# A change to a kernel

A Trainium2 kernel in raw Bass. Each change is traced through the code before it is run; then its result is given, and at the end why.

## The inputs

From the reference program:

~~~python
kernel_name = 'mk_sandwich_d1_jaxref_r4_55cc02'
~~~

The reference program's inputs, by name, type and shape:

~~~text
L0_attn_query: float32 [2, 2048, 256]
L0_attn_key_param: float32 [1, 32, 256]
L0_attn_Wq: float32 [256, 256]
L0_attn_bq: float32 [256]
L0_attn_Wk: float32 [256, 256]
L0_attn_bk: float32 [256]
L0_attn_Wv: float32 [256, 256]
L0_attn_bv: float32 [256]
L0_attn_Wo: float32 [256, 256]
L0_attn_bo: float32 [256]
L0_ffn_slot_query: float32 [1, 16, 256]
L0_ffn_d_Wq: float32 [256, 256]
L0_ffn_d_Wk: float32 [256, 256]
L0_ffn_d_Wv: float32 [256, 256]
L0_ffn_d_Wo: float32 [256, 256]
L0_ffn_d_bq: float32 [256]
L0_ffn_d_bk: float32 [256]
L0_ffn_d_bv: float32 [256]
L0_ffn_d_bo: float32 [256]
L0_ffn_c_Wq: float32 [256, 256]
L0_ffn_c_Wk: float32 [256, 256]
L0_ffn_c_Wv: float32 [256, 256]
L0_ffn_c_Wo: float32 [256, 256]
L0_ffn_c_bq: float32 [256]
L0_ffn_c_bk: float32 [256]
L0_ffn_c_bv: float32 [256]
L0_ffn_c_bo: float32 [256]
L0_ffn_e_ln_g: float32 [16, 256]
L0_ffn_e_ln_b: float32 [16, 256]
L0_ffn_e_W1: float32 [16, 256, 1024]
L0_ffn_e_b1: float32 [16, 1024]
L0_ffn_e_Wg: float32 [16, 256, 1024]
L0_ffn_e_bg: float32 [16, 1024]
L0_ffn_e_W2: float32 [16, 1024, 256]
L0_ffn_e_b2: float32 [16, 256]
~~~

## The kernel

This version passes the check below. Parts that the changes do not touch are left out, as marked.

~~~python
from contextlib import ExitStack
import concourse.bass as bass
from concourse import mybir
ALU = mybir.AluOpType
ACT = mybir.ActivationFunctionType
F32 = mybir.dt.float32
BF16 = mybir.dt.bfloat16
I32 = mybir.dt.int32
AX_X = mybir.AxisListType.X
P = 128
D = 256
C = D // P
NB, L = 2, 2048
NH, DH = 16, 16
NS = 32
NE, FF = 16, 1024
J = FF // P
TG = 4
# ... lines 19 to 27 left out
CO = 4
SCALE = DH ** -0.5
def build(nc, A, out):
    with ExitStack() as ctx:
        def sb(name, shape, dt=F32):
            return ctx.enter_context(nc.sbuf_tensor(name, shape, dt))
        def sem(name):
            return ctx.enter_context(nc.semaphore(name))
        bank = [ctx.enter_context(nc.psum_tensor(f"bank{i}", [P, 512], F32)) for i in range(8)]
        x = sb("x", [P, NB * KT, D])
# ... lines 38 to 42 left out
        yn = work[:, 4096:8192].rearrange("p (t d) -> p t d", d=D)
# ... lines 44 to 58 left out
        aWq, aWk, aWv, dWq, dWk = (
            work[:, 512 * i:512 * i + 512].rearrange("p (c d) -> p c d", c=C) for i in range(5))
        kp = work[0:NS, 2560:2816]
        b2 = work[0:NE, 2816:3072]
        aWo = sb("aWo", [P, C, D])
        sq = sb("sq", [NE, D])
        cWo = aWo
        def fold(at, n, parts=P):
            return work[0:parts, 4096 + at:4096 + at + n]
        aWqT = fold(0, 512).rearrange("p (m c q) -> p m c q", m=2, c=C)
        dWkT = fold(512, 512).rearrange("p (m c q) -> p m c q", m=2, c=C)
        bdK = fold(1024, 512).rearrange("p (m h s) -> p m h s", m=2, h=8)
        bdQ = fold(2048, 256).rearrange("p (m h s) -> p m h s", m=2, h=8)
# ... lines 72 to 78 stand in the diff
        ident = sb("ident", [P, P])
        mask = sb("mask", [P, 8])
        masks = sb("masks", [P, 8])
        sel = sb("sel", [P, NE])
        ones3 = sb("ones3", [3, P], BF16)
        mhalf = sb("mhalf", [P, TG])
        tiny = sb("tiny", [P, 1])
        rk = sb("rk", [P, TOP])
        sel32 = sb("sel32", [P, 32])
# ... lines 88 to 96 stand in the diff
        Wd = sb("Wd", [P, C, D])
        vrep = sb("vrep", [P, NH, DH])
        jmask = sb("jmask", [P, 4])
        ab3 = sb("ab3", [3, D], BF16)
        cbo = sb("cbo", [P, D])
        stats = sb("stats", [P, 3, TG, 6])
        mv = sb("mv", [P, 3, TG, 2])
        veps = sb("veps", [P, 3, TG])
        rstd = sb("rstd", [P, 3, TG])
        shift = sb("shift", [P, 3, TG])
        xin = sb("xin", [P, TG, D])
        y = sb("y", [P, TG, D])
# ... lines 109 to 114 stand in the diff
        exc = sb("exc", [P, HR])
        rcnt = sb("rcnt", [P, HR])
        tauf = sb("tauf", [P, HR])
        tot = sb("tot", [P, 2, GB + 1])
        ahead = sb("ahead", [P, NG + 1])
# ... lines 120 to 135 left out
        abo = Wz[:, 0, 0:D]
        cWk = Wz[:, 1, :].rearrange("p (c d) -> p c d", c=C)
# ... lines 138 to 145 left out
        lng = xin[0:NE, 0, :]
        lnb = xin[0:NE, 1, :]
        dbo = xin[0:NE, 2, :]
        b1 = xin[:, 3, 0:P]
        bg = xin[:, 3, P:2 * P]
# ... lines 151 to 162 left out
        ug = xin[:, 0:3, :].rearrange("p q (j x) -> p q j x", x=32)
        hcol = top[:, :, :].rearrange("p r k -> p (r k)")[:, 0:192].rearrange("p (q c x) -> p q c x", q=EB, c=C)
        spare = above[:, :].bitcast(F32)
        ugT = (over(512, 512), y[:, 1:3, :].rearrange("p q n -> p (q n)"), Wz[:, 0, :])
# ... lines 167 to 185 left out
        csum = work[:, 7232:7296]
        crs = work[:, 7296:7360]
        vmean = work[:, 7360:7362]
        xs = A['L0_attn_query'].rearrange("b (p j) d -> p b j d", p=P)
        xt = A['L0_attn_query'].rearrange("b (t p) d -> p (b t) d", p=P)
# ... lines 191 to 196 stand in the diff
        q_in = sem("q_in")
        xin_in = sem("xin_in")
        x_in = sem("x_in")
        bd_ready = sem("bd_ready")
        h_ps = sem("h_ps")
        h_sb = sem("h_sb")
        consts = sem("consts")
        pe_part = sem("pe_part")
        dve_part = sem("dve_part")
# ... lines 206 to 210 left out
        rst = [sem(f"rst{k}") for k in range(3)]
        y_ready = sem("y_ready")
# ... lines 213 to 290 left out
        centred = sem("centred")
        c_out = sem("c_out")
        stored = [sem(f"stored{q}") for q in range(CO)]
        bT = bank[0:2]; bZ = bank[2:4]; bA = bank[4:6]
# ... lines 295 to 301 stand in the diff
        (S_GT, S_ZM, S_H, S_SLOT, S_T) = range(1, 6)
        MS = S_T
        NMX = 2 * GB + 2
        CP = PREP + 2 * ND - 1
        portions = [(j, 0, TG) for j in range(NG - 1)] + [(NG - 1, 0, 2), (NG - 1, 2, TG)]
        CS = PREP + 2 * MS
        LONE = NG - 3
# ... lines 309 to 328 stand in the diff
            def load(i, b):
                sp.dma_start(xin[:, :, :], xs[:, b, bass.ds(i * TG - b * KT, TG), :]).then_inc(xin_in, 16)
            load(0, 0)
            for dst, src, s in first_by_sync:
                sp.dma_start(dst, src).then_inc(s, 16)
# ... lines 334 to 341 stand in the diff
                next_load(i, 1)
            def spill(g):
                sp.wait_ge(x_new, g + 1)
                sp.dma_start(ot[:, g * TG:(g + 1) * TG, :], x[:, g * TG:(g + 1) * TG, :]).then_inc(spilled[g // 2], 16)
            def fetch(n):
# ... lines 347 to 353 left out
                if k < 2:
                    src = A[('L0_ffn_e_W1', 'L0_ffn_e_Wg')[k]].rearrange("e (p c) f -> p e c f", c=C)[:, e, :, :]
                else:
                    src = A['L0_ffn_e_W2'].rearrange("e (c j p) d -> p e c j d", c=2, p=P)[:, e, :, :, :]
                if n % R == R - 1:
                    for c in range(2):
                        dst = place_half(n, c)
                        if k < 2:
                            sp.dma_start(dst, src[:, c, :]).then_inc(e_in[n % R], 16)
                        else:
                            sp.dma_start(dst.rearrange("p (j d) -> p j d", d=D), src[:, c, :, :]).then_inc(e_in[n % R], 16)
                elif k < 2:
                    sp.dma_start(slots_of[n % R].rearrange("p (c f) -> p c f", c=C), src).then_inc(e_in[n % R], 16)
                else:
                    sp.dma_start(slots_of[n % R].rearrange("p (c j d) -> p c j d", c=2, d=D), src).then_inc(e_in[n % R], 16)
# ... lines 369 to 379 left out
            def mixer(w, name, form):
                sp.dma_start(w, A[name].rearrange(form, c=C)).then_inc(w_in3, 16)
            spill(0)
            sp.wait_ge(z_ps, NG * TG)
            sp.dma_start(abo, A['L0_attn_bo'].rearrange("(o d) -> o d", o=1).broadcast_to([P, D])).then_inc(abo_in, 16)
# ... lines 385 to 395 left out
            for dst, src in ((lng, A['L0_ffn_e_ln_g']), (lnb, A['L0_ffn_e_ln_b']),
# ... lines 397 to 401 left out
                sp.dma_start(dst, src).then_inc(w_in2, 16)
            sp.dma_start(cWq, A['L0_ffn_c_Wq'].rearrange("(p c) n -> p c n", c=C)).then_inc(q_in, 16)
# ... lines 404 to 449 left out
            sp.wait_ge(dve_part, PREP + 2 * MS)
# ... lines 451 to 484 left out
            for q in range(CO):
                sp.wait_ge(stored[q], 16 * (sum(j % CO == q for j, _, _ in portions)))
        @block.gpsimd
        def _(pool):
            pool.memset(ident[:, :], 0.0).then_inc(consts, 1)
# ... lines 490 to 516 left out
            def hold(s, value):
                pool.wait_ge(s, value)
                pool.nop(nofuse=True)
            def roots(k, i):
                if k == 2 and not (isinstance(i, int) and i == 0):
                    hold(yn_ready, i * TG)
                hold(mean[k], i * TG + TG)
# ... lines 524 to 528 left out
                pool.tensor_tensor(shift[:, k, :], shift[:, k, :], rstd[:, k, :], ALU.mult).then_inc(rst[k], 1)
            def values(g, tiles=range(TG)):
                b = g // GB
                for t in tiles:
                    if g > 0:
                        pool.wait_ge(h_ps, g * TG + (t + 1 - TG))
                    pool.tensor_tensor(bdh[:, t, :].rearrange("p (j e) -> p j e", e=DH),
                                       vrep[:, g * TG + t - b * NH, :].unsqueeze(1).broadcast_to([P, 4, DH]),
                                       jmask[:, :].unsqueeze(2).broadcast_to([P, 4, DH]),
                                       ALU.mult).then_inc(bd_ready, 1)
            def lower(i, b):
                hold(tau_ready, i + 1)
                z3 = scr[b][:, :, bass.ds(i * TG - b * KT, TG), :]
                pool.tensor_tensor(z3, z3, tauf[:, :].rearrange("p (h t) -> p h t", h=NH).unsqueeze(3)
                                   .broadcast_to([P, NH, TG, NS]), ALU.subtract).then_inc(lowered, 1)
            def subtract(i, b):
                hold(cum, i * 3 + 3)
                for u in range(2):
                    h = slice(u * NH // 2, (u + 1) * NH // 2)
                    pool.tensor_tensor(d[:, :].rearrange("p (h t s) -> p h t s", h=NH, t=TG)[:, h, :, :],
                                       scr[b][:, h, bass.ds(i * TG - b * KT, TG), :],
                                       tau[:, :].rearrange("p (h t) -> p h t", h=NH)[:, h, :].unsqueeze(3)
                                       .broadcast_to([P, NH // 2, TG, NS]), ALU.subtract).then_inc(diff, 1)
            def slot_root(b):
                pool.wait_ge(smean, 2 * b + 2)
                pool.tensor_scalar(sveps[:, :], smv[:, 1:2], EPS, None, ALU.add).then_inc(srst, 1)
                pool.wait_ge(srst, 2 * b + 1)
                pool.tensor_tensor(srstd[:, :], sveps[:, :], mhalf[0:NE, 0:1], ALU.pow).then_inc(srst, 1)
            roots(0, 0)
            roots(0, 1)
            with pool.Fori(0, GB - 1) as i:
                subtract(i, 0)
                roots(0, i + 2)
                lower(i, 0)
            subtract(GB - 1, 0)
            roots(0, GB + 1)
            lower(GB - 1, 0)
            pool.wait_ge(dve_part, PREP)
# ... lines 567 to 602 left out
            pool.wait_ge(dve_part, PREP + 2 * MS)
# ... lines 604 to 612 left out
            def weigh(j, q):
                for u in range(2):
                    pool.wait_ge(c_rs, j * 2 + (u + 1))
                    pv = prob[:, q, 2 * u:2 * u + 2, :].rearrange("p t (h e) -> p (t h) e", e=NE)
                    pool.tensor_tensor(pv, pv, crs[:, u * 32:(u + 1) * 32].unsqueeze(2).broadcast_to([P, 32, NE]), ALU.mult)\
                        .then_inc(c_prob, 1)
            def out_roots(k):
                j, lo, hi = portions[k]
                w = k % 3
                hold(c_mean, j * TG + hi)
                if k >= LONE + 3:
                    hold(c_out, k - 2)
                elif k >= 3:
                    hold(c_norm, tiles_by(k - 3))
# ... lines 627 to 637 left out
            weigh(1, 1)
            for j in range(2, NG):
                weigh(j, j % 2)
                out_roots(j - 2)
            for k in range(NG - 2, len(portions)):
# ... lines 643 to 649 stand in the diff
            def norm_y(i, guard=True, tiles=range(TG)):
                act.wait_ge(rst[0], i + 1)
# ... lines 652 to 658 stand in the diff
                    act.wait_ge(z_ps, i * TG)
                for c in range(C):
                    act.activation(yT[:, c, :], bT[c][:, :], ACT.Copy, bias=1.0).then_inc(yT_sb, 1)
            def put_scores(i, b, tiles):
                for t in tiles:
                    act.wait_ge(z_ps, i * TG + (t + 1))
                    act.activation(scr[b][:, :, bass.ds(i * TG + (t - b * KT), 1), :].rearrange("p h o s -> p (h o) s"),
                                   bZ[t % 2][:, :].rearrange("p (h s) -> p h s", h=NH), ACT.Copy).then_inc(z_sb, 1)
# ... lines 667 to 690 left out
            def take_h(n):
# ... lines 692 to 694 left out
                act.activation(hoT[:, n % 2, :, :].rearrange("p m n -> p (m n)"), psH, ACT.Copy).then_inc(h_sb, 1)
            def take_o(n):
# ... lines 697 to 700 left out
                act.activation(o[:, g % 2, n % TG, :], psO, ACT.Copy).then_inc(o_sb, 1)
            def norm_o(g, tiles=range(TG)):
                act.wait_ge(rst[1], g + 1)
                for t in tiles:
                    scaled(1, t, o[:, g % 2, t, :], o[:, g % 2, t, :]).then_inc(o_norm, 1)
            def second_norm(g):
                act.wait_ge(rst[2], g + 1)
                if g >= GB:
                    act.wait_ge(g_ps, 2 * (g - GB) + 2)
                for t in range(TG):
                    scaled(2, t, yn[:, (g % GB) * TG + t, :], x[:, g * TG + t, :]).then_inc(yn_ready, 1)
            def put_norm(g):
                act.wait_ge(ynT_ps, g + 1)
                for c in range(C):
                    act.activation(ynT[:, g, c, :], bT[c][:, :], ACT.Copy, bias=1.0).then_inc(ynT_sb, 1)
            def put_slot_scores(g):
                at = (g % GB) * GT
                for m in range(2):
                    act.wait_ge(s_ps, g * 2 + (m + 1))
                    act.activation(s_all[:, m, at:at + GT], bT[m][:, :], ACT.Copy).then_inc(s_sb, 1)
# ... lines 721 to 730 left out
                act.wait_ge(maxed, NMX + 13)
                act.activation(fade[:, :], fade[:, :], ACT.Exp).then_inc(exped, 1)
            def put_probabilities(n):
                act.wait_ge(pT_ps, n + 1)
                if n >= 2:
# ... lines 736 to 746 stand in the diff
                clamp(i)
                mark(i)
                norm_y(i + 2)
                put_scores(i + 1, 0, range(2, TG))
                put_yT(i + 2)
                put_scores(i + 2, 0, range(2))
# ... lines 753 to 755 left out
            norm_y(4)
            put_scores(3, 0, range(2, TG))
            put_yT(4)
            put_scores(4, 1, range(2))
# ... lines 760 to 762 left out
            norm_y(5)
            put_scores(4, 1, range(2, TG))
            put_yT(5)
            signs(3, 0)
            put_scores(5, 1, range(2))
# ... lines 768 to 775 left out
            norm_y(6)
            put_scores(5, 1, range(2, TG))
# ... lines 778 to 784 left out
            put_scores(6, 1, range(2))
# ... lines 786 to 793 left out
            norm_y(7, tiles=range(2))
            take_o(4)
            norm_o(0)
            put_scores(6, 1, range(2, TG))
# ... lines 798 to 904 left out
            def put_cpT(j):
                for u in range(2):
# ... lines 907 to 909 left out
                    act.activation(cpT[:, u, :], bA[u][:, :], ACT.Copy).then_inc(c_pT_sb, 1)
            def put_out(j):
                for u in range(2):
# ... lines 913 to 915 left out
                    act.activation(co[j % CO][:, 2 * u:2 * u + 2, :], bank[6 + u][:, :], ACT.Copy).then_inc(co_sb, 1)
            def apply_out(k):
                j, lo, hi = portions[k]
                act.wait_ge(c_rst, k + 1)
                for t in range(lo, hi):
                    scaled(k % 3, t, co[j % CO][:, t, :], co[j % CO][:, t, :]).then_inc(c_norm, 1)
            exps(0, 0)
            exps(1, 1)
            act.wait_ge(pe_part, CP + 6)
            act.activation(Wc[:, 1, :, :].rearrange("p c n -> p (c n)"), bank[2][:, :], ACT.Copy).then_inc(laid, 1)
# ... lines 926 to 935 left out
        def _(pe):
            def turn_y(i):
                pe.wait_ge(y_ready, i * TG + TG)
                if i > 0:
                    pe.wait_ge(yT_sb, 2 * i)
                for t in range(TG):
                    for c in range(C):
                        mm = pe.transpose(bT[c][:, t * P:(t + 1) * P], y[:, t, c::C], ident[:, :])
                mm.then_inc(yT_ps, 1)
            def scores_of(i, tiles):
                pe.wait_ge(yT_sb, i * 2 + 2)
                for t in tiles:
                    n = i * TG + t
                    if n >= 2:
                        pe.wait_ge(topped, n - 1)
                    for c in range(C):
                        mm = pe.matmul(bZ[t % 2][:, :], yT[:, c, t * P:(t + 1) * P], Wz[:, c, :],
                                       start=(c == 0), stop=(c == C - 1))
                    mm.then_inc(z_ps, 1)
# ... lines 955 to 1011 left out
            def turn_p(n):
# ... lines 1013 to 1019 left out
                ps = bZ[1] if n < 8 else bA[n % 2]
                for u in range(2):
                    for m in range(2):
                        mm = pe.transpose(ps[:, (u * 2 + m) * P:(u * 2 + m + 1) * P],
                                          s_all[:, m, (2 * k + u) * P:(2 * k + u + 1) * P], ident[:, :])
                mm.then_inc(pT_ps, 1)
            def mix_p(n):
# ... lines 1027 to 1032 left out
                for u in range(2):
                    kt = 2 * (n % (KT // 2)) + u
                    for c in range(C):
                        mm = pe.matmul((bZ[0] if n < 8 else bank[7])[:, c * 2 * P:(c + 1) * 2 * P], yn[:, kt, c::C],
# ... lines 1037 to 1039 left out
            def to_slots(b, step):
                pe.wait_ge(dve_part, PREP + b * MS + (S_GT, S_ZM, S_H, S_SLOT)[step])
                if step == 0:
                    for m in range(2):
                        for c in range(C):
                            mm = pe.matmul(bZ[0][:, m * P:(m + 1) * P], gT[:, c, m, :], dWv[:, c, m * P:(m + 1) * P],
                                           start=(c == 0), stop=(c == C - 1))
                elif step == 1:
                    if b == 0:
                        for m in range(2):
                            mm = pe.matmul(bZ[1][:, m * NE:(m + 1) * NE], zm[:, m, :], sel[:, :], start=True, stop=True)
                    else:
                        for m in range(2):
                            mm = pe.matmul(bZ[1][:, m * NE:(m + 1) * NE], za[:, m, :], sel[:, :], start=(m == 0), stop=False)
                        for m in range(2):
                            mm = pe.matmul(bZ[1][:, m * NE:(m + 1) * NE], zm[:, m, :], sel[:, :], start=False, stop=(m == 1))
                elif step == 2:
                    for m in range(2):
                        mm = pe.matmul(bZ[0][0:NE, 0:D], hT[:, m, :], dWo[:, m, :], start=(m == 0), stop=(m == 1))
                else:
                    for c in range(C):
                        pe.transpose(bZ[1][:, c * NE:(c + 1) * NE], slot[:, c::C], ident[0:NE, 0:NE])
                        mm = pe.transpose(bZ[1][:, 32 + c * NE:32 + (c + 1) * NE], hid[:, c::C], ident[0:NE, 0:NE])
                mm.then_inc(pe_part, 1)
            def keep_clock(bk, times):
                idle = chain[:, :, :].rearrange("p r k -> p (r k)")
                for _ in range(times):
                    pe.matmul(bank[bk][:, :], idle[:, 0:P], idle, start=True, stop=True)
            def sum_moved(b):
                if b == 1:
                    pe.wait_ge(h_sb, KT)
# ... lines 1071 to 1106 stand in the diff
                                   start=(c == 0), stop=(c == 1))
            mm.then_inc(pe_part, 1)
# ... lines 1109 to 1123 stand in the diff
                scores_of(i + 2, range(2))
            pe.wait_ge(dve_part, PREP)
            keep_clock(7, 10)
            sum_moved(0)
            heads_of(0, range(3))
            scores_of(5, range(2, TG))
            turn_y(6)
            heads_of(0, range(3, 5))
            scores_of(6, range(2))
            heads_of(0, range(5, TG + 2))
            heads_of(1, range(3))
            scores_of(6, range(2, TG))
            heads_of(1, range(3, 4))
            turn_y(7)
            heads_of(1, range(4, 5))
            scores_of(7, range(2))
# ... lines 1140 to 1144 left out
            scores_of(7, range(2, TG))
# ... lines 1146 to 1214 left out
            pe.wait_ge(dve_part, PREP + MS)
# ... lines 1216 to 1220 left out
            pe.wait_ge(dve_part, PREP + 2 * MS)
# ... lines 1222 to 1279 left out
            for w, at in ((cWk, 0), (cWv, 64)):
# ... lines 1281 to 1284 left out
                mm.then_inc(pe_part, 1)
            def fold_queries(b):
# ... lines 1287 to 1290 left out
                mm.then_inc(pe_part, 1)
            def fold_values(b):
                for m in range(2):
                    mm = pe.matmul(bank[(4, 3)[b]][:, m * D:(m + 1) * D], cbV[:, m, b, :, :], cWo[:, m, :], start=True, stop=True)
                mm.then_inc(pe_part, 1)
            pe.wait_ge(dve_part, CS + 1)
            fold_queries(0)
            pe.wait_ge(dve_part, CS + 2)
# ... lines 1299 to 1334 left out
            pe.wait_ge(dve_part, CS + 3)
            scores(0)
            scores(1)
            pe.wait_ge(dve_part, CS + 4)
            fold_queries(1)
            fold_values(1)
            pe.wait_ge(dve_part, CS + 5)
            for j in range(NG):
                turn_prob(j)
                if j + 2 == GB:
                    pe.wait_ge(laid, 1)
                    pe.wait_ge(dve_part, CS + 6)
# ... lines 1347 to 1351 left out
        def _(v):
            steps = [0]
            def hold(s, value):
                v.wait_ge(s, value)
                v.nop(nofuse=True)
            def own(ins, wait=True):
                steps[0] += 1
                ins.then_inc(prep, 1)
                if wait:
                    v.wait_ge(prep, steps[0])
            def split3(dst, src):
                h = aT[0:3, :, :].rearrange("p a n -> p (a n)").bitcast(BF16)
                n = src.shape[1]
# ... lines 1365 to 1368 left out
                own(v.tensor_copy(hs[0], src))
                own(v.tensor_tensor(r1, src, hs[0], ALU.subtract))
                own(v.tensor_copy(hs[1], r1))
                own(v.tensor_tensor(r2, r1, hs[1], ALU.subtract))
                own(v.tensor_copy(hs[2], r2))
                own(v.tensor_scalar(t0, hs[0], ident[0:3, 0:1], None, ALU.mult))
                own(v.scalar_tensor_tensor(out=t1, in0=hs[1], scalar=ident[0:3, 1:2], in1=t0, op0=ALU.mult, op1=ALU.add))
                return v.scalar_tensor_tensor(out=dst, in0=hs[2], scalar=ident[0:3, 2:3], in1=t1, op0=ALU.mult, op1=ALU.add)
            def spread(dst, src, m):
                n = src.shape[1]
                return v.tensor_tensor(dst, src.unsqueeze(1).broadcast_to([P, 8, n]),
                                       m[:, :].unsqueeze(2).broadcast_to([P, 8, n]), ALU.mult)
            v.wait_ge(consts, 16 + TOP)
            def statistics(k, i, src):
                for t in range(TG):
                    v.bn_stats(stats[:, k, t, :], src(t)).then_inc(stat[k], 1)
                hold(stat[k], i * TG + TG)
                for t in range(TG):
                    v.bn_aggr(mv[:, k, t, :], stats[:, k, t, :]).then_inc(mean[k], 1)
# ... lines 1388 to 1400 stand in the diff
                own(v.tensor_tensor(lift[:, k, :], bcol[:, column, :], lift[:, k, :], ALU.subtract))
                own(v.tensor_scalar(lift[:, k, :], lift[:, k, :], 1.0 / D, None, ALU.mult))
                for m in range(2):
                    r_ = v.tensor_scalar(dst[:, m, :, :].rearrange("p c q -> p (c q)"), ps[:, m * 256:(m + 1) * 256],
                                         lift[:, k, m:m + 1], None, ALU.add)
# ... lines 1406 to 1412 stand in the diff
            for m in range(2):
# ... lines 1414 to 1428 stand in the diff
                                        ALU.add), wait=m == 1)
                own(spread(bdQ[:, 0, :, :], dQT[:, 0, :], masks), wait=False)
                spread(bdQ[:, 1, :, :], dQT[:, 1, :], masks).then_inc(dve_part, 1)
                v.wait_ge(pe_part, M_V)
                v.tensor_copy(vrep[:, :, :].rearrange("p h e -> p (h e)"), bank[6][:, 0:D]).then_inc(dve_part, 1)
            def keep_dispatch():
                v.wait_ge(pe_part, M_WD)
                v.tensor_copy(Wd[:, :, :].rearrange("p c n -> p (c n)"), bank[4][:, :]).then_inc(dve_part, 1)
            rows = [P, NH, TG, NS]
# ... lines 1438 to 1440 left out
            rcnt3 = rcnt[:, :].rearrange("p (h t) -> p h t", h=NH).unsqueeze(3).broadcast_to(rows)
            def sort_top(i, tiles):
                for t in tiles:
                    hold(z_sb, i * TG + (t + 1))
                    for h in range(NH):
                        mx = v.max(top[:, h * TG + t, :], bZ[t % 2][:, h * NS:(h + 1) * NS])
                    mx.then_inc(topped, 1)
            def threshold(i):
# ... lines 1449 to 1453 left out
                v.scalar_tensor_tensor(out=top[:, :, :], in0=top[:, :, :], scalar=-1.0,
                                       in1=rk[:, :].unsqueeze(1).broadcast_to([P, HR, TOP]),
                                       op0=ALU.add, op1=ALU.mult).then_inc(cum, 1)
                v.wait_ge(cum, i * 3 + 2)
                v.tensor_reduce(tau[:, :], top[:, :, :], AX_X, ALU.max).then_inc(cum, 1)
# ... lines 1459 to 1462 left out
            def count(i, b, marks):
                v.wait_ge(relued, i * 2 + 2)
                v.tensor_reduce(exc[:, :], d3, AX_X, ALU.add).then_inc(newton, 1)
# ... lines 1466 to 1472 left out
            def fold_marks(i):
# ... lines 1474 to 1478 left out
                v.tensor_reduce(cnt[:, :], a2[:, :, 0:NS // 4], AX_X, ALU.add).then_inc(newton, 1)
# ... lines 1480 to 1491 left out
            def settle(i, b, marks):
                new_threshold(i, steps_ahead(i, b) + (2 if marks else 3))
                v.tensor_reduce(tot[:, 0, bass.ds(i - b * GB, 1)], cnt[:, :], AX_X, ALU.add).then_inc(newton, 1)
# ... lines 1495 to 1497 left out
            def finish_last():
# ... lines 1499 to 1504 left out
                for u in range(2):
                    v.wait_ge(relued, i * 2 + (u + 1))
                    v.tensor_reduce(exc[:, u * HR // 2:(u + 1) * HR // 2], part_of(d3, u), AX_X, ALU.add).then_inc(newton, 1)
# ... lines 1508 to 1518 left out
            def check(b):
# ... lines 1520 to 1531 left out
                v.tensor_reduce(flagi[:, :], psH[0:1, 0:n], AX_X, ALU.max).then_inc(found, 1)
                hold(found, 2 * b + 2)
                with v.If(v.value_load(flagi[0:1, 0:1]) > 0):
                    with v.Fori(0, GB) as g:
                        z3 = scr[b][:, :, bass.ds(g * TG, TG), :]
                        with v.Fori(0, FIXES) as s:
# ... lines 1538 to 1541 left out
                            v.tensor_reduce(cnt[:, :], a3, AX_X, ALU.add).then_inc(fix, 1)
                            v.tensor_reduce(exc[:, :], d3, AX_X, ALU.add).then_inc(fix, 1)
# ... lines 1544 to 1576 left out
            def join_add(g):
                v.wait_ge(o_norm, g * TG + TG)
                tiles = x[:, g * TG:(g + 1) * TG, :]
                v.tensor_tensor(tiles, tiles, o[:, g % 2, :, :], ALU.add).then_inc(x_new, 1)
            def join_statistics(g):
                v.wait_ge(x_new, g + 1)
                if g > 0:
                    v.wait_ge(rst[2], g)
                statistics(2, g, lambda t: x[:, g * TG + t, :])
            def group_maximum(g):
                at = (g % GB) * GT
                for m in range(2):
                    v.wait_ge(s_sb, 2 * g + m + 1)
                    v.tensor_reduce(pmax[:, m, g % GB:g % GB + 1], s_all[:, m, at:at + GT], AX_X, ALU.max).then_inc(maxed, 1)
            def batch_maximum():
                v.wait_ge(maxed, NMX - 2)
                v.tensor_reduce(smax[:, :], pmax[:, :, 0:GB], AX_X, ALU.max).then_inc(maxed, 1)
                v.wait_ge(maxed, NMX - 1)
                v.tensor_scalar(nmax[:, :], smax[:, :], -1.0, None, ALU.mult).then_inc(maxed, 1)
            def early_maximum():
                v.wait_ge(maxed, NMX + 4)
                v.tensor_reduce(pmax[:, :, GB], pmax[:, :, 0:2], AX_X, ALU.max).then_inc(maxed, 1)
                v.wait_ge(maxed, NMX + 5)
                v.tensor_scalar(nmax[:, :], pmax[:, :, GB], -1.0, None, ALU.mult).then_inc(maxed, 1)
            def late_maximum():
                v.wait_ge(maxed, NMX + 10)
                v.tensor_reduce(smax[:, :], pmax[:, :, 2:GB + 1], AX_X, ALU.max).then_inc(maxed, 1)
# ... lines 1604 to 1612 left out
            def merge():
# ... lines 1614 to 1623 left out
                for m in range(2):
                    v.scalar_tensor_tensor(out=za[:, m, :].rearrange("p (h j) -> p h j", h=8),
                                           in0=psH[:, m * P:(m + 1) * P].rearrange("p (h j) -> p h j", h=8),
                                           scalar=share[:, m:m + 1], in1=mask[:, :].unsqueeze(2).broadcast_to([P, 8, DH]),
                                           op0=ALU.mult, op1=ALU.mult).then_inc(merged, 1)
            def to_slots(b, step):
                p0, s0 = PREP + b * ND, b * NSL
                if step == 0:
# ... lines 1632 to 1638 left out
                    ps = bZ[0] if b == 0 else bank[7]
                    v.tensor_copy(gT[:, 0, :, :], ps[:, 0:2 * P].rearrange("p (m n) -> p m n", m=2)).then_inc(slots, 1)
                    v.tensor_copy(gT[:, 1, :, :], ps[:, 2 * P:4 * P].rearrange("p (m n) -> p m n", m=2)).then_inc(dve_part, 1)
                elif step == 1:
                    v.wait_ge(pe_part, p0 + D_Z)
                    for m in range(2):
                        z_ = v.scalar_tensor_tensor(out=zm[:, m, :].rearrange("p (h j) -> p h j", h=8),
                                                    in0=bZ[0][:, m * P:(m + 1) * P].rearrange("p (h j) -> p h j", h=8),
                                                    scalar=rsum[:, m:m + 1],
                                                    in1=mask[:, :].unsqueeze(2).broadcast_to([P, 8, DH]),
                                                    op0=ALU.mult, op1=ALU.mult)
                        z_.then_inc((slots, dve_part)[m], 1)
                elif step == 2:
                    v.wait_ge(pe_part, p0 + D_H)
                    for m in range(2):
                        h_ = v.tensor_scalar(hT[:, m, :], bZ[1][:, m * NE:(m + 1) * NE], bcol[:, DBV, m:m + 1], None, ALU.add)
                        h_.then_inc((slots, dve_part)[m], 1)
                elif step == 3:
                    v.wait_ge(pe_part, p0 + D_SLOT)
                    v.tensor_tensor(slot, bZ[0][0:NE, 0:D], sq[:, :], ALU.add).then_inc(slots, 1)
# ... lines 1659 to 1668 left out
                    v.tensor_tensor(hid, hid, lnb, ALU.add).then_inc(dve_part, 1)
                else:
                    v.wait_ge(pe_part, p0 + D_T)
                    v.tensor_copy(slotT[:, :, b, :], bZ[1][:, 0:32].rearrange("p (c e) -> p c e", c=C)).then_inc(slots, 1)
                    v.tensor_copy(hidT[:, :, b, :], bZ[1][:, 32:64].rearrange("p (c e) -> p c e", c=C)).then_inc(dve_part, 1)
# ... lines 1674 to 1690 stand in the diff
                threshold(i + 1)
            batch_of_scores(0, 0)
            with v.Fori(1, GB - 1) as i:
                batch_of_scores(i, 0)
            batch_of_scores(GB - 1, 0)
            check(0)
            v.wait_ge(x_in, 16)
            for i in range(GB, NG - 1):
                g = i - GB
                if i + 2 < NG:
                    first_statistics(i + 2)
# ... lines 1702 to 1717 left out
            for n in range(KT + 2, 2 * KT + 2):
# ... lines 1719 to 1731 left out
                if n == 22:
                    v.wait_ge(w_in2, 16 * N_W2)
                    own(v.tensor_tensor(sq[:, :], sq[:, :], dbo, ALU.add))
# ... lines 1735 to 1753 left out
            raised(2, cWqT, bT[0][:, :], CBQ, lambda r_: own(r_, wait=False))
# ... lines 1755 to 1760 left out
            for b in range(NB):
                own(v.tensor_tensor(slotT[:, :, b, :], slotT[:, :, b, :], b2T, ALU.add), wait=b == NB - 1)
            def keep_down(e):
                v.wait_ge(down_ps, e + 1)
                v.tensor_copy(dn, bank[6][:, 0:D]).then_inc(dn_sb, 1)
# ... lines 1766 to 1770 left out
            def expert(h, k, first=False):
# ... lines 1772 to 1777 left out
                v.tensor_tensor(pre.rearrange("p g (a j) b -> p (g a) j b", a=2),
                                bank[3 + q][:, :].rearrange("p (j k x) -> p k j x", j=4, k=4)[:, :, :, 0:NB],
                                bT1[:, bass.ds(e, 1), :, :].rearrange("p o g (a j) -> p (o g a) j", a=2).unsqueeze(3)
                                .broadcast_to([P, 4, 4, NB]), ALU.add).then_inc(pred, 1)
# ... lines 1782 to 1792 left out
            v.wait_ge(pe_part, CP + 2)
            for m in range(2):
                own(v.tensor_scalar(cKT[:, m, :, :], bank[0][:, m * 32:(m + 1) * 32].rearrange("p (b e) -> p b e", b=NB),
                                    bcol[:, CBK, m:m + 1], None, ALU.add), wait=m == 1)
            own(spread(cbK[:, 0, 0, :, :], cKT[:, 0, 0, :], masks), wait=False)
            spread(cbK[:, 1, 0, :, :], cKT[:, 1, 0, :], masks).then_inc(dve_part, 1)
            v.wait_ge(pe_part, CP + 3)
            for m in range(2):
                own(v.tensor_scalar(cVT[:, m, :, :], bank[5][:, 64 + m * 32:64 + (m + 1) * 32].rearrange("p (b e) -> p b e", b=NB),
                                    bcol[:, CBV, m:m + 1], None, ALU.add), wait=m == 1)
            own(spread(cbV[:, 0, 0, :, :], cVT[:, 0, 0, :], mask), wait=False)
            spread(cbV[:, 1, 0, :, :], cVT[:, 1, 0, :], mask).then_inc(dve_part, 1)
            own(spread(cbK[:, 0, 1, :, :], cKT[:, 0, 1, :], masks), wait=False)
            own(spread(cbK[:, 1, 1, :, :], cKT[:, 1, 1, :], masks), wait=False)
            v.wait_ge(pe_part, CP + 4)
            v.tensor_copy(Wc[:, 0, :, :].rearrange("p c n -> p (c n)"), bank[1][:, :]).then_inc(dve_part, 1)
            own(spread(cbV[:, 0, 1, :, :], cVT[:, 0, 1, :], mask), wait=False)
            spread(cbV[:, 1, 1, :, :], cVT[:, 1, 1, :], mask).then_inc(dve_part, 1)
            def keep_values(b):
                v.wait_ge(pe_part, CP + (5, 7)[b])
# ... lines 1813 to 1815 left out
                r_.then_inc(dve_part, 1)
            def centre_values():
                v.wait_ge(dve_part, CS + 6)
                v.tensor_reduce(vmean, Vc[:, 1, :, :], AX_X, ALU.add).then_inc(centred, 1)
                v.wait_ge(centred, 1)
                v.tensor_scalar(vmean, vmean, 1.0 / D, None, ALU.mult).then_inc(centred, 1)
# ... lines 1822 to 1824 left out
            def soften(j, q):
                for u in range(2):
# ... lines 1827 to 1829 left out
                    v.tensor_reduce(cm, ps, AX_X, ALU.max).then_inc(c_max, 1)
                    v.wait_ge(c_max, j * 2 + (u + 1))
                    v.tensor_tensor(prob[:, q, 2 * u:2 * u + 2, :].rearrange("p t (h e) -> p (t h) e", e=NE), ps,
                                    cm.unsqueeze(2).broadcast_to([P, 32, NE]), ALU.subtract).then_inc(c_sub, 1)
            def total(j, q, first=False):
                for u in range(2):
                    half = slice(u * 32, (u + 1) * 32)
                    v.wait_ge(c_exp, j * 2 + (u + 1))
                    v.tensor_reduce(csum[:, half], prob[:, q, 2 * u:2 * u + 2, :].rearrange("p t (h e) -> p (t h) e", e=NE),
                                    AX_X, ALU.add).then_inc(c_sum, 1)
# ... lines 1840 to 1857 left out
            def add_stream(k):
# ... lines 1859 to 1861 left out
                tiles = co[j % CO][:, lo:hi, :]
                v.tensor_tensor(tiles, tiles, x[:, j * TG + lo:j * TG + hi, :], ALU.add).then_inc(c_out, 1)
# ... lines 1864 to 1915 left out
~~~

## The check

Each version is built for the chip and then run in the instruction-level simulator with its race detector on. The run must end, and the outputs must be finite and agree with the reference within bounds. A version can fail by a data race, a semaphore race, a deadlock, NaN or inf, wrong values, a read of memory that it has not written, or a refusal by the build. The simulator fills memory that was never written with NaN and refuses most reads of bytes that still belong to an earlier tile.

## Change 1, to the kernel above

~~~diff
--- before.py
+++ after.py
@@ -72,7 +72,8 @@
         aKT = fold(2304, 64).rearrange("p (m s) -> p m s", m=2)
         aKT4 = fold(3488, 256).rearrange("p (m s) -> p m s", m=2)
         dQT = fold(2432, 32).rearrange("p (m s) -> p m s", m=2)
-        brow = fold(2464, P, 18)
+        browA = fold(2464, P, 4)
+        browB = fold(3744, P, 14)
         bo3 = fold(2592, D, 3)
         bvrow = fold(3104, D, 1)
         ones1 = fold(3360, P, 1)
@@ -88,9 +89,9 @@
         chain = sb("chain", [P, HR, TOP], BF16)
         miscT = sb("miscT", [P, 146])
         kpT = miscT[:, 0:64].rearrange("p (c s) -> p c s", c=C)
-        sqT = miscT[:, 64:96].rearrange("p (c s) -> p c s", c=C)
-        b2T = miscT[:, 96:128].rearrange("p (c s) -> p c s", c=C)
-        bcol = miscT[:, 128:146].rearrange("p (v m) -> p v m", m=2)
+        bcol = miscT[:, 64:82].rearrange("p (v m) -> p v m", m=2)
+        sqT = miscT[:, 82:114].rearrange("p (c s) -> p c s", c=C)
+        b2T = miscT[:, 114:146].rearrange("p (c s) -> p c s", c=C)
         ABQ, ABK, ABV, DBQ, DBK, DBV, CBQ, CBK, CBV = range(9)
         lift = sb("lift", [P, 3, 2])
         Wz = sb("Wz", [P, C, 512])
@@ -109,6 +110,7 @@
         yT = sb("yT", [P, C, GT])
         d = sb("d", [P, TG * 512])
         above = sb("above", [P, TG * 512], BF16)
+        xin1 = d[:, 0:1024].rearrange("p (t d) -> p t d", t=TG)
         top = sb("top", [P, HR, TOP])
         tau = sb("tau", [P, HR])
         cnt = sb("cnt", [P, HR])
@@ -191,6 +193,12 @@
         ot = out.rearrange("b (t p) d -> p (b t) d", p=P)
         w_in = sem("w_in")
         w_in1 = sem("w_in1")
+        k_in = sem("k_in")
+        wq_in = sem("wq_in")
+        wk_in = sem("wk_in")
+        xin1_in = sem("xin1_in")
+        wz_ps = sem("wz_ps")
+        wz_sb = sem("wz_sb")
         bo_in = sem("bo_in")
         w_in2 = sem("w_in2")
         w_in3 = sem("w_in3")
@@ -295,7 +303,7 @@
         psH = bank[6][:, 0:D]
         psO = bank[7][:, 0:D]
         N_W2, N_W3 = 7, 3
-        (M_MISC, M_AQ, M_KQ, M_WZ, M_DK, M_DQ, M_V, M_WD) = range(1, 9)
+        (M_KP, M_AQ, M_KQ, M_MISC, M_WZ, M_DK, M_DQ, M_V, M_WD) = range(1, 10)
         PREP = M_WD
         (D_Z, D_H, D_SLOT, D_T) = range(1, 5)
         ND = D_T
@@ -309,20 +317,23 @@
         def tiles_by(k):
             return portions[k][0] * TG + portions[k][2]
         def biases(names):
-            return [(brow[2 * v:2 * v + 2, :], A[name].rearrange("(m p) -> m p", p=P), w_in) for v, name in names]
+            return [(browA[2 * v:2 * v + 2, :] if v < 2 else browB[2 * v - 4:2 * v - 2, :],
+                     A[name].rearrange("(m p) -> m p", p=P), k_in if v < 2 else w_in) for v, name in names]
         def weight(w, name, form, s):
             return w, A[name].rearrange(form, c=C), s
         rows_of = list(enumerate(('L0_attn_bq', 'L0_attn_bk', 'L0_attn_bv', 'L0_ffn_d_bq', 'L0_ffn_d_bk',
                                   'L0_ffn_d_bv', 'L0_ffn_c_bq', 'L0_ffn_c_bk', 'L0_ffn_c_bv')))
-        first_by_sync = [weight(aWk, 'L0_attn_Wk', "(p c) n -> p c n", w_in), weight(aWq, 'L0_attn_Wq', "(p c) n -> p c n", w_in),
-                         (kp, A['L0_attn_key_param'][0], w_in)] + biases(rows_of[:6])
-        first_by_scalar = [(sq[:, :], A['L0_ffn_slot_query'][0], w_in), (b2, A['L0_ffn_e_b2'], w_in)] + biases(rows_of[6:]) + [
-            (bo3, A['L0_attn_bo'].rearrange("(o d) -> o d", o=1).broadcast_to([3, D]), bo_in),
-            (cbo[:, :], A['L0_ffn_c_bo'].rearrange("(o d) -> o d", o=1).broadcast_to([P, D]), bo_in)] + [
+        first_by_sync = [weight(aWq, 'L0_attn_Wq', "(p c) n -> p c n", wq_in), weight(aWk, 'L0_attn_Wk', "(p c) n -> p c n", wk_in)]
+        second_by_sync = [
             weight(dWk, 'L0_ffn_d_Wk', "(p c) n -> p c n", w_in1), weight(dWq, 'L0_ffn_d_Wq', "(p c) n -> p c n", w_in1),
             (bvrow, A['L0_attn_bv'].rearrange("(o d) -> o d", o=1), w_in1),
             weight(aWv, 'L0_attn_Wv', "(c p) n -> p c n", w_in1), weight(aWo[:, :, :], 'L0_attn_Wo', "(c p) n -> p c n", w_in1)]
-        N_W0, N_W1 = (sum(s is which for _, _, s in first_by_sync + first_by_scalar) for which in (w_in, w_in1))
+        first_by_scalar = [(kp, A['L0_attn_key_param'][0], k_in)] + biases(rows_of[:2]) + [
+            (sq[:, :], A['L0_ffn_slot_query'][0], w_in), (b2, A['L0_ffn_e_b2'], w_in)] + biases(rows_of[2:]) + [
+            (bo3, A['L0_attn_bo'].rearrange("(o d) -> o d", o=1).broadcast_to([3, D]), bo_in),
+            (cbo[:, :], A['L0_ffn_c_bo'].rearrange("(o d) -> o d", o=1).broadcast_to([P, D]), bo_in)]
+        N_K, N_W0, N_W1 = (sum(s is which for _, _, s in first_by_sync + second_by_sync + first_by_scalar)
+                           for which in (k_in, w_in, w_in1))
         block = ctx.enter_context(nc.Block())
         @block.sync
         def _(sp):
@@ -334,8 +345,11 @@
             def next_load(i, b):
                 sp.wait_ge(y_ready, i * TG)
                 load(i, b)
-            next_load(1, 0)
-            next_load(2, 0)
+            sp.dma_start(xin1, xs[:, 0, TG:2 * TG, :]).then_inc(xin1_in, 16)
+            for dst, src, s in second_by_sync:
+                sp.dma_start(dst, src).then_inc(s, 16)
+            sp.wait_ge(y_ready, TG)
+            load(2, 0)
             sp.dma_start(x[:, :, :], xt).then_inc(x_in, 16)
             next_load(3, 0)
             with sp.Fori(GB, NG) as i:
@@ -643,7 +657,7 @@
                 out_roots(k)
         @block.scalar
         def _(act):
-            for dst, src, s in first_by_scalar[:-5]:
+            for dst, src, s in first_by_scalar:
                 act.dma_start(dst, src).then_inc(s, 16)
             def scaled(k, t, dst, src):
                 return act.activation(dst, src, ACT.Identity, bias=shift[:, k, t:t + 1], scale=rstd[:, k, t:t + 1])
@@ -652,7 +666,8 @@
                 if guard:
                     act.wait_ge(yT_ps, i)
                 for t in tiles:
-                    scaled(0, t, y[:, t, :], xin[:, t, :]).then_inc(y_ready, 1)
+                    rows = xin1 if isinstance(i, int) and i == 1 else xin
+                    scaled(0, t, y[:, t, :], rows[:, t, :]).then_inc(y_ready, 1)
             def put_yT(i, guard=True):
                 act.wait_ge(yT_ps, i + 1)
                 if guard:
@@ -736,11 +751,13 @@
                     act.wait_ge(g_ps, n - 1)
                 act.activation(pT[:, n % 2, :], (bZ[1] if n < KT // 2 else bA[n % 2])[:, :], ACT.Copy).then_inc(pT_sb, 1)
             norm_y(0, guard=False)
-            for dst, src, s in first_by_scalar[-5:]:
-                act.dma_start(dst, src).then_inc(s, 16)
             put_yT(0, guard=False)
-            norm_y(1)
-            put_scores(0, 0, range(TG))
+            act.wait_ge(wz_ps, 1)
+            act.activation(Wz[:, 1, :], bZ[1][:, :], ACT.Copy).then_inc(wz_sb, 1)
+            norm_y(1, tiles=range(3))
+            put_scores(0, 0, range(1))
+            norm_y(1, tiles=range(3, TG))
+            put_scores(0, 0, range(1, TG))
             put_yT(1)
             put_scores(1, 0, range(2))
             with act.Fori(0, GB - 2) as i:
@@ -1071,36 +1088,47 @@
                 pe.wait_ge(compared, b + 1)
                 pe.matmul(psH[0:1, 0:GB + b], unit[:, :], tot[:, 1, 0:GB + b], start=True, stop=True).then_inc(found, 1)
             pe.wait_ge(consts, 16 + TOP)
-            pe.wait_ge(w_in, 16 * N_W0)
+            pe.wait_ge(k_in, 16 * N_K)
             for c in range(C):
                 pe.transpose(bank[7][:, c * NS:(c + 1) * NS], kp[:, c::C], ident[0:NS, 0:NS])
-                pe.transpose(bank[7][:, 64 + c * NE:64 + (c + 1) * NE], sq[:, c::C], ident[0:NE, 0:NE])
-                pe.transpose(bank[7][:, 96 + c * NE:96 + (c + 1) * NE], b2[:, c::C], ident[0:NE, 0:NE])
-            pe.transpose(bank[7][:, 128:146], brow, ident[0:18, 0:18]).then_inc(pe_part, 1)
+            pe.transpose(bank[7][:, 64:68], browA, ident[0:4, 0:4]).then_inc(pe_part, 1)
             def turn_weight(w, bk):
                 for m in range(2):
                     for c in range(C):
                         mm = pe.transpose(bank[bk][:, (m * 2 + c) * P:(m * 2 + c + 1) * P], w[:, c, m * P:(m + 1) * P],
                                           ident[:, :])
                 mm.then_inc(pe_part, 1)
+            pe.wait_ge(wq_in, 16)
             turn_weight(aWq, 5)
-            pe.wait_ge(dve_part, M_MISC)
+            pe.wait_ge(dve_part, M_KP)
+            pe.wait_ge(wk_in, 16)
             for m in range(2):
                 for c in range(C):
                     mm = pe.matmul(bank[4][:, m * NS:(m + 1) * NS], aWk[:, c, m * P:(m + 1) * P], kpT[:, c, :],
                                    start=(c == 0), stop=(c == 1))
             mm.then_inc(pe_part, 1)
-            turn_y(0)
-            pe.wait_ge(dve_part, M_KQ)
+            pe.wait_ge(w_in, 16 * N_W0)
+            pe.transpose(bank[6][:, 0:14], browB, ident[0:14, 0:14])
             for c in range(C):
+                pe.transpose(bank[6][:, 14 + c * NE:14 + (c + 1) * NE], sq[:, c::C], ident[0:NE, 0:NE])
+                mm = pe.transpose(bank[6][:, 46 + c * NE:46 + (c + 1) * NE], b2[:, c::C], ident[0:NE, 0:NE])
+            mm.then_inc(pe_part, 1)
+            def fold_scores(c):
                 for m in range(2):
                     mm = pe.matmul(bZ[c][:, m * 256:(m + 1) * 256], aWqT[:, m, c, :], bdK[:, m, :, :],
                                    start=True, stop=True)
-            mm.then_inc(pe_part, 1)
+                return mm
+            pe.wait_ge(dve_part, M_KQ)
+            fold_scores(0).then_inc(pe_part, 1)
+            turn_y(0)
+            fold_scores(1).then_inc(wz_ps, 1)
             pe.wait_ge(dve_part, M_WZ)
+            pe.wait_ge(wz_sb, 1)
             scores_of(0, range(2))
             pe.wait_ge(w_in1, 16 * N_W1)
             turn_weight(dWk, 5)
+            scores_of(0, range(2, TG))
+            turn_y(1)
             for m in range(2):
                 for c in range(C):
                     mm = pe.matmul(bank[4][:, 64 + m * NE:64 + (m + 1) * NE], dWq[:, c, m * P:(m + 1) * P], sqT[:, c, :],
@@ -1109,15 +1137,13 @@
             for m in range(2):
                 pe.matmul(bank[6][:, 0:D], aKT4[:, m, :], aWv[:, m, :], start=(m == 0), stop=False)
             pe.matmul(bank[6][:, 0:D], ones1, bvrow, start=False, stop=True).then_inc(pe_part, 1)
-            turn_y(1)
-            scores_of(0, range(2, TG))
+            scores_of(1, range(2))
             pe.wait_ge(dve_part, M_DQ)
             for c in range(C):
                 for m in range(2):
                     mm = pe.matmul(bank[4][:, c * D + m * P:c * D + (m + 1) * P], dWkT[:, m, c, :], bdQ[:, m, :, :],
                                    start=True, stop=True)
             mm.then_inc(pe_part, 1)
-            scores_of(1, range(2))
             for i in range(GB):
                 scores_of(i + 1, range(2, TG))
                 turn_y(i + 2)
@@ -1388,13 +1414,15 @@
             def xtile(i, t):
                 return x[:, bass.ds(i * TG + t, 1), :].rearrange("p o d -> p (o d)")
             def first_statistics(i):
-                hold(xin_in, i * 16 + 16)
+                if isinstance(i, int) and i < 2:
+                    hold((xin_in, xin1_in)[i], 16)
+                    statistics(0, i, lambda t: (xin, xin1)[i][:, t, :])
+                    return
+                hold(xin_in, i * 16)
                 statistics(0, i, lambda t: xin[:, t, :])
             first_statistics(0)
-            own(v.tensor_reduce(sel32[:, :], ident[:, :].rearrange("p (k x) -> p x k", x=32), AX_X, ALU.add))
-            own(v.tensor_reduce(sel[:, :], ident[:, :].rearrange("p (h e) -> p e h", e=NE), AX_X, ALU.add))
-            v.wait_ge(pe_part, M_MISC)
-            v.tensor_copy(miscT[:, :], bank[7][:, 0:146]).then_inc(dve_part, 1)
+            v.wait_ge(pe_part, M_KP)
+            v.tensor_copy(miscT[:, 0:68], bank[7][:, 0:68]).then_inc(dve_part, 1)
             v.wait_ge(pe_part, M_AQ)
             def raised(k, dst, ps, column, finish):
                 own(v.tensor_reduce(lift[:, k, :], ps.rearrange("p (m n) -> p m n", m=2), AX_X, ALU.add))
@@ -1406,7 +1434,7 @@
                     if m == 0:
                         own(r_, wait=False)
                 finish(r_)
-            v.wait_ge(dve_part, M_MISC)
+            v.wait_ge(dve_part, M_KP)
             raised(0, aWqT, bank[5][:, :], ABQ, lambda r_: r_.then_inc(dve_part, 1))
             v.wait_ge(dve_part, M_AQ)
             v.wait_ge(pe_part, M_KQ)
@@ -1414,15 +1442,21 @@
                 own(v.tensor_scalar(aKT[:, m, :], bank[4][:, m * NS:(m + 1) * NS], bcol[:, ABK, m:m + 1], None, ALU.add), wait=m == 1)
             own(spread(bdK[:, 0, :, :], aKT[:, 0, :], masks), wait=False)
             spread(bdK[:, 1, :, :], aKT[:, 1, :], masks).then_inc(dve_part, 1)
+            v.wait_ge(pe_part, M_MISC)
+            v.tensor_copy(miscT[:, 68:146], bank[6][:, 0:78]).then_inc(dve_part, 1)
             for m in range(2):
                 own(v.tensor_copy(aKT4[:, m, :].rearrange("p (j s) -> p j s", j=4),
                                   aKT[:, m, :].unsqueeze(1).broadcast_to([P, 4, NS])), wait=False)
+            first_statistics(1)
             v.wait_ge(pe_part, M_WZ)
-            own(v.tensor_copy(Wz[:, 0, :], bZ[0][:, :]), wait=False)
-            v.tensor_copy(Wz[:, 1, :], bZ[1][:, :]).then_inc(dve_part, 1)
-            def fold_dispatch():
+            v.tensor_copy(Wz[:, 0, :], bZ[0][:, :]).then_inc(dve_part, 1)
+            own(v.tensor_reduce(sel32[:, :], ident[:, :].rearrange("p (k x) -> p x k", x=32), AX_X, ALU.add), wait=False)
+            own(v.tensor_reduce(sel[:, :], ident[:, :].rearrange("p (h e) -> p e h", e=NE), AX_X, ALU.add), wait=False)
+            def fold_dispatch_keys():
                 v.wait_ge(pe_part, M_DK)
+                v.wait_ge(dve_part, M_WZ)
                 raised(1, dWkT, bank[5][:, :], DBK, lambda r_: r_.then_inc(dve_part, 1))
+            def fold_dispatch_queries():
                 v.wait_ge(pe_part, M_DQ)
                 for m in range(2):
                     own(v.tensor_scalar(dQT[:, m, :], bank[4][:, 64 + m * NE:64 + (m + 1) * NE], bcol[:, DBQ, m:m + 1], None,
@@ -1674,17 +1708,18 @@
                     v.wait_ge(slots, s0 + NSL)
             NW = 6
             NSL = 8
-            first_statistics(1)
             v.wait_ge(bo_in, 32)
             own(split3(ab3[:, :], bo3))
             sort_top(0, range(2))
-            fold_dispatch()
+            fold_dispatch_keys()
             sort_top(0, range(2, TG))
             threshold(0)
-            keep_dispatch()
+            fold_dispatch_queries()
             def batch_of_scores(i, b):
                 first_statistics(i + 2)
                 sort_top(i + 1, range(2))
+                if isinstance(i, int) and i == 0:
+                    keep_dispatch()
                 count(i, b, True)
                 settle(i, b, True)
                 sort_top(i + 1, range(2, TG))
~~~

### Trace

1. The hunks in order.
 - `brow` splits into `browA` (fold 2464, 4 partitions) and `browB` (fold 3744, 14 partitions).
 - `miscT` columns are reordered: `kpT` 0:64, `bcol` 64:82, `sqT` 82:114, `b2T` 114:146.
 - `xin1` is a new view of `d[:, 0:1024]`.
 - New semaphores are `k_in`, `wq_in`, `wk_in`, `xin1_in`, `wz_ps`, `wz_sb`.
 - The PE milestones become nine, with `M_KP` first and `M_MISC` fourth.
 - The DMA lists are redistributed over sync and scalar.
 - Sync loads group 1 into `xin1` with no wait, then loads group 2 after `y_ready` reaches `TG`.
 - Scalar issues all its DMAs first, reads `xin1` in `norm_y(1)`, copies `Wz[:, 1, :]` from `bZ[1]`, and splits `norm_y(1)` and `put_scores(0)`.
 - PE splits the misc transposes over banks 7 and 6, splits `fold_scores`, and moves `turn_y` and `scores_of`.
 - Vector gets the new `first_statistics`, two misc copies, `first_statistics(1)` moved before the `M_WZ` wait, `sel32`/`sel` moved, and the dispatch folds split and moved.

2. Views. `browB` covers work columns 7840:7968, clear of `aKT4` (fold 3488:3744 is 7584:7840) and inside the 8192 that `yn` slices. `miscT[:, 0:68]` takes bank 7 columns 0:68: 64 of `kpT` and four bias columns, names v=0,1. `miscT[:, 68:146]` takes 78 columns of bank 6: 14 biases, then `sqT` at 68+14=82 and `b2T` at 68+46=114. Both match the views.

3. Milestones. PE increments in order KP, AQ, KQ, MISC, then `fold_scores(0)` for WZ, then DK. Vector increments `dve_part`: copy (1), `raised(0)` (2), `bdK` (3), misc copy (4), `Wz[:, 0]` (5), `dWkT` (6), `bdQ` (7). The names agree. Bank 6 is rewritten for `M_V` only after PE has waited for `M_WZ`, which follows the misc copy.

4. Can `scores_of(0, range(2))` clobber the fold in `bZ`? Tile 0 writes `bZ[0]` after `dve_part` reaches `M_WZ`, and tile 1 writes `bZ[1]` after `pe.wait_ge(wz_sb, 1)`. Both copies have been read out, and `Wz` is whole.

5. Can the new order block? Scalar does `norm_y(1)` tiles 0 to 2 needing `rst[0]` 2, hence vector's `first_statistics(1)`, which needs only `xin1_in` and `M_MISC`. Then `put_scores(0, range(1))` needs `z_ps` 1. PE `scores_of(0, range(2, TG))` needs `topped` 1 and 2, given by `sort_top(0, range(2))` after `z_sb` 2. Scalar reaches that after tile 3 of `norm_y(1)`, whose waits are already met. `turn_y(1)` then needs `y_ready` 8. Vector's `fold_dispatch_keys` needs `M_DK`; in PE order `turn_y(1)` stands before the matmuls that make it, and these wait only for `y_ready` 8 and `yT_sb` 2. `keep_dispatch` needs `M_WD`, which needs `M_DQ` from `fold_dispatch_queries`, issued earlier. No cycle appears.

6. Load counts: `hold(xin_in, i * 16)` at i=2 asks 32, which is loads 0 and 2; at i=7 it asks 112, seven loads. Load 1 no longer counts there, so this agrees.

7. When does Pool write `d`, over `xin1`? `subtract(0, 0)` does `hold(cum, 3)`, given by `threshold(0)` after `sort_top(0, range(2, TG))`, which holds `z_sb` 4. That copy follows all of `norm_y(1)` on Scalar, a strict FIFO. The reads of `xin1` are done.

8. What did the old load of group 1 order besides `xin` itself? Formerly `next_load(1, 0)` did `sp.wait_ge(y_ready, i * TG)`, that is 4, and vector's `first_statistics(1)` held `xin_in` 32. So vector reached group 1 only after `norm_y(0)` had finished. That in turn had waited for `rst[0]` 1, so Pool's `roots(0, 0)` had finished too. Now the sync line `sp.dma_start(xin1, xs[:, 0, TG:2 * TG, :]).then_inc(xin1_in, 16)` has no wait, and the vector hold is `hold((xin_in, xin1_in)[i], 16)`.

9. Who shares buffers over groups 0 and 1? `statistics(0, i, ...)` writes `stats[:, 0, t, :]` and `mv[:, 0, t, :]`, with index k and t only; there is no copy per group. Its body is printed whole: `bn_stats`, `hold(stat[k], i * TG + TG)`, `bn_aggr`. It contains no wait on `rst`. Pool's `roots(0, 0)` holds `mean[0]` 4 and computes `shift[:, 0, :]` and `rstd[:, 0, :]` from the aggregates. Its middle lines are left out, but `mv` is what `mean` announces. Pool signals completion on `rst[0]`.

10. Does another wait put vector after Pool? Before `first_statistics(1)`, vector waits for `consts`, `xin_in`, `stat[0]`, `pe_part` up to `M_MISC`, `dve_part`, `prep` and `xin1_in`. PE up to `M_MISC` waits for `consts`, `k_in`, `wq_in`, `wk_in`, `w_in` and `dve_part`; `turn_y(0)`, the first that waits for `y_ready`, comes after `M_WZ`. Scalar issues its DMAs before `norm_y(0)`. The `consts` increments shown come from Pool set-up before `roots`. No path leads from `rst[0]` or `y_ready` to the group 1 `bn_aggr`. The Trainium skill's architecture page says that engines are independent and synchronise only through semaphores. So the vector write of `mv[:, 0]` is unordered with Pool's read. Contrast `join_statistics`, which has `v.wait_ge(rst[2], g)` exactly for this.

11. Next in the chain: `roots(0, 1)` holds `mean[0]` 8 and rewrites `shift[:, 0, :]` and `rstd[:, 0, :]`, which `norm_y(0)` reads on Scalar through `scaled(0, ...)`. The printed guard, `if k == 2 and not ...: hold(yn_ready, ...)`, covers only k=2. For k=0 the order came from the old load chain, now cut. Whether a left-out line guards it is not shown, but the `mv` pair stands without it.

12. For later groups the chain still holds, since load 3 waits for `y_ready` 12. Load 2 needs only `y_ready` 4, which completes `norm_y(0)` and not group 1, so `first_statistics(2)` itself is unordered with `roots(0, 1)` by that wait. Vector, however, has by then taken `sort_top(0, range(2))`, whose `z_sb` 2 follows `norm_y(1)` on Scalar. That pair closes.

13. Weighing: counts, banks, layouts and progress close. The remaining fault is the lost order between group 0's consumers and group 1's statistics: `mv`, then probably `shift` and `rstd`. In timing, Pool may well finish early because vector's weight folding comes between, so values could come out right. The missing order is what a race detector reports. The forecast is a data race.

Verdict before the run: it fails with a data race (chance of passing: 17 in 100).

### Result

The version failed with a data race.

~~~text
RaceCondition: Single-core race (core 0)
WRITE(mv) without proper synchronization with prior op READ(mv) which is Pool instruction #30, but this WRITE is only synchronized with Pool instructions through #29.
Prior Instruction I-323 :  PL TensorScalarPtr out=[dt.float32@veps_set:[[12, 128], [1, 4]]] in=[dt.float32@mv_set+1:[[24, 128], [2, 4]], 0.00001] op0=AluOpType.add reverse0=False op1=AluOpType.bypass reverse1=False apply_transpose=False is_tensor_scalar_addr=False is_scalar_tensor_tensor=False is_tensor_tensor_scan=False negate_second_output=False  update:S[vare0]++1
Current Instruction I-3612 : DVE BNStatsAggregate out=[dt.float32@mv_set:[[24, 128], [1, 2]]] in=[dt.float32@stats_set:[[72, 128], [1, 6]]]  update:S[mean0]++1
~~~

## Trying a fix

Steps 8 to 11 found it: Vector I-3612 writes `mv` (`mean0`) unordered with Pool #30, I-323, which reads `mv` into `veps`. Waiting for `y_ready` `TG` before `first_statistics(1)` restores both orders; `rst[0]` 1 alone leaves `norm_y(0)` reading `shift` and `rstd` while `roots(0, 1)` may rewrite them.

~~~diff
--- before.py
+++ after.py
@@ -1448,4 +1448,5 @@
                 own(v.tensor_copy(aKT4[:, m, :].rearrange("p (j s) -> p j s", j=4),
                                   aKT[:, m, :].unsqueeze(1).broadcast_to([P, 4, NS])), wait=False)
+            v.wait_ge(y_ready, TG)
             first_statistics(1)
             v.wait_ge(pe_part, M_WZ)
~~~

`y_ready` 4 follows Scalar's reads in `norm_y(0)`, which follow Pool's `rst[0]` 1, so both buffer orders close. `norm_y(0, guard=False)` needs nothing from Vector beyond `first_statistics(0)`, so the wait cannot block. Later `y_ready` increments need `rst[0]` 2 and hence come after this wait. Group 2 is ordered by `z_sb` 2. The risk left is a second fault that this one hid, perhaps over `d` in a left-out line. Chance of passing: 84 in 100.

The patched version passed the check.

The run confirms that `v.wait_ge(y_ready, TG)` closes the reported `mv` pair and neither deadlocks nor lets a further fault show; the patched version was not run on a chip. By the code it orders the `shift` and `rstd` pairs too, though no run tested that alone. That `rst[0]` 1 alone would leave them open rests on the left-out lines of `roots` holding no guard for k=0. It gives up the overlap of Vector's group 1 statistics with `norm_y(0)`. By the code, group 1's `bn_stats` need not wait: for group 1, the same wait inside `statistics` before `bn_aggr` would do. That form was not run.

## Why change 1 failed

The deciding rule, that engines synchronise only through semaphores, comes from the Trainium skill's architecture page. Before the change the wait in `next_load(1, 0)` protected these lines, since Vector held the count of the load that it released. A chip has the same missing order and could form group 0's variance from group 1's data; whether its timing would do so is not run.

The trace in hindsight. The forecast was right. Steps 8 to 10 decided it: the removed load chain, the shared `mv[:, 0]`, and the search for another path. The message confirms that pair.

Step 5 is false where it says "in PE order `turn_y(1)` stands before the matmuls that make it". `M_DK` is 6, raised by `turn_weight(dWk, 5)`, which stands before `turn_y(1)`; the matmuls after `turn_y(1)` raise `M_DQ`, 7. Its finding of no cycle survives, and the patched version ran to its end.

Steps 9 and 11 rested partly on the left-out middle of `roots`; the message settles the `mv` read. The second hazard of step 11, `shift` and `rstd`, is not named by the message, and whether a left-out line guards it is not shown; the patched version orders it in any case through `v.wait_ge(y_ready, TG)`, which stands before the `mean[0]` 8 that `roots(0, 1)` holds.

To carry over. When a load moves to its own buffer and drops its wait, list every other buffer that wait also ordered, such as `mv`, `shift` and `rstd` here. For each whose old reader and new writer are on different engines, find another semaphore path from the one to the other.
